# A change to a kernel

A Trainium2 kernel in raw Bass. Each change is traced through the code before it is run; then its result is given, and at the end why.

## The inputs

From the reference program:

~~~python
kernel_name = 'mk_decoder_postln_d1_seqx_r4_54f300'
~~~

The reference program's inputs, by name, type and shape:

~~~text
x: float32 [1, 2048, 256]
ctx_1024: float32 [1, 1601, 256]
L0_attn_wq: float32 [256, 256]
L0_attn_bq: float32 [256]
L0_attn_wk: float32 [256, 256]
L0_attn_bk: float32 [256]
L0_attn_wv: float32 [256, 256]
L0_attn_bv: float32 [256]
L0_attn_wo: float32 [256, 256]
L0_attn_bo: float32 [256]
L0_xattn_learnable_matrix: float32 [256, 256]
L0_ffn_shared_w1: float32 [1024, 256]
L0_ffn_shared_w2: float32 [256, 1024]
L0_ffn_experts_w1: float32 [8, 1024, 256]
L0_ffn_experts_w2: float32 [8, 256, 1024]
L0_ffn_gate_w: float32 [8, 256]
~~~

## The kernel

This version passes the check below. Parts that the changes do not touch are left out, as marked.

~~~python
import numpy as np
import concourse.bass as bass
from concourse import mybir
from contextlib import ExitStack
S = 2048
D = 256
H = 16
DH = D // H
CTX = 1601
HID = 1024
NE = 8
P = 128
DC = D // P
NT = S // P
QB = 512
NQ = S // QB
TPQ = QB // P
HC = HID // P
CT = (CTX + P - 1) // P
CLAST = CTX - (CT - 1) * P
EPS = 1e-5
NX = NE + 1
WE = 2 * DC * HID
WU = NX * WE // H
TB = 2
TW = TB * P
MAX_TILES = 2 * S // TW + NE - 1
NSLOT = MAX_TILES * TW
ROW = D + 4
BEST_SLOT, TOKEN, GATE, GATE_DIFF = range(D, ROW)
NEG = -1.0e30
WSCALE = 256.0
Q_HALF, K_HALF = (0, 0, 1), (0, 1, 0)
SLOTS = len(Q_HALF)
GROUP = P // 2
MROW = SLOTS * DH
MAX_ROWS = (MROW, GROUP + MROW)
MAX_DMAS = 16 * len(MAX_ROWS)
NSTACK = 4
QUADS = [(qb, 4 * k) for qb in range(NQ) for k in range(qb + 1)]
NQUAD = len(QUADS)
PIECES = [(t, c, min(QB, (t + 1) * P - c)) for t in range(NT) for c in range(0, (t + 1) * P, QB)]
NPIECE = len(PIECES)
VW = 32
LAST_QUAD = [max(s for s, (b, _) in enumerate(QUADS) if b == qb) for qb in range(NQ)]
STACK_DMAS = 16 * 2 * 2 * SLOTS
# ... lines 47 to 77 stand in the diff
    return 0 if group == part else 1
def form_piece(nc, bank, qstack, kstack, ident16, hide_keys, slot, n, group):
    t, c, w = PIECES[n]
    diagonal = c + w == (t + 1) * P
    rows = group_rows(group, MROW)
    mm = nc.tensor.matmul(bank[:, 0:w], qstack[rows, slot, t * P:(t + 1) * P],
                          kstack[rows, slot, c:c + w], start=True, stop=not diagonal)
    if diagonal:
        rows = group_rows(group, GROUP)
        for part, (a, b) in enumerate(((0, P), (GROUP, P))):
            copy = hide_half(group, part)
            mm = nc.tensor.matmul(bank[:, w - P + a:w - P + b], ident16[rows, copy], hide_keys[rows, copy, a:b],
                                  start=False, stop=part == 1)
    return mm
def reduce_piece(nc, X, ALU, bank, partial, n):
    t, c, w = PIECES[n]
    return nc.vector.tensor_reduce(out=partial[:, t, c // QB:c // QB + 1], in_=bank[:, 0:w], axis=X, op=ALU.max)
def load_stack(sp, qstack, kstack, q_split, k_split, h, slot, signal):
    for group in range(2):
        for s in range(SLOTS):
# ... lines 98 to 106 stand in the diff
    ACT = mybir.ActivationFunctionType
    X = mybir.AxisListType.X
    q_split = nc.dram_tensor("q_split", (2, D, S), f16).ap()
    k_split = nc.dram_tensor("k_split", (2, D, S), f16).ap()
    w_split_d = nc.dram_tensor("w_split_d", (2, P, NX * WE), f16).ap()
    sorted_x = nc.dram_tensor("sorted_x", (NSLOT, ROW), f32).ap()
    by_token = nc.dram_tensor("by_token", (3 * S + NSLOT, D), f32).ap()
    whole = ExitStack()
    with whole:
        def keep(name, shape, dt):
            return whole.enter_context(nc.sbuf_tensor(name, shape, dt))
        rows = keep("rows", [P, NT, ROW], f32)
        res = rows[:, :, 0:D]
        mats = keep("mats", [P, 2 * DC * D], f32)
        wo_split = mats[:, 0:DC * D].bitcast(f16).rearrange("p (s c n) -> p s c n", s=2, c=DC)
        xm = mats[:, DC * D:].rearrange("p (c n) -> p c n", c=DC)
        gate_split = keep("gate_split", [P, 2, DC, NE], f16)
        ident32 = keep("ident32", [P, P], f32)
# ... lines 125 to 127 left out
        with ExitStack() as two:
            attn = two.enter_context(nc.sbuf_tensor("attn", [P, NT, DH + D], f32))
            with ExitStack() as three:
                bo_rows = three.enter_context(nc.sbuf_tensor("bo_rows", [P, D], f32))
                values = three.enter_context(nc.sbuf_tensor("values", [P, H, NT, VW], f32))
                qstack = three.enter_context(nc.sbuf_tensor("qstack", [P, NSTACK, S], f16))
                kstack = three.enter_context(nc.sbuf_tensor("kstack", [P, NSTACK, S], f16))
                ident16 = three.enter_context(nc.sbuf_tensor("ident16", [P, 2, P], bf16))
                hide_keys = three.enter_context(nc.sbuf_tensor("hide_keys", [P, 2, P], bf16))
                partial = three.enter_context(nc.sbuf_tensor("partial", [P, NT, NQ], f32))
                neg_max = three.enter_context(nc.sbuf_tensor("neg_max", [P, NT], f32))
                max_row = three.enter_context(nc.sbuf_tensor("max_row", [NT, P], f16))
                hide_queries = three.enter_context(nc.sbuf_tensor("hide_queries", [P, 2, P], bf16))
                zeros16 = three.enter_context(nc.sbuf_tensor("zeros16", [P, P], bf16))
                ones16 = three.enter_context(nc.sbuf_tensor("ones16", [P, QB], bf16))
                fold = three.enter_context(nc.sbuf_tensor("fold", [P, VW], f32))
                w_scale = three.enter_context(nc.sbuf_tensor("w_scale", [P, 1], f32))
                no_token = three.enter_context(nc.sbuf_tensor("no_token", [P, 1, ROW], f32))
                stack_in = [three.enter_context(nc.semaphore(f"stack_in{n}")) for n in range(NSTACK)]
                max_in = three.enter_context(nc.semaphore("max_in"))
# ... lines 148 to 157 left out
def project(nc, f32, f16, ALU, ACT, x, xT, ctx_n, ctxT, wq, wk, wv, wo, b_qk, bv, bo, lm, gT,
# ... lines 159 to 162 left out
    with es:
        def sb(name, shape, dt):
            return es.enter_context(nc.sbuf_tensor(name, shape, dt))
        def sem(name):
            return es.enter_context(nc.semaphore(name))
        xT_sb = sb("xT_sb", [P, DC, S], f32)
        x_split = sb("x_split", [P, 2, DC, S], f16)
        w_in = sb("w_in", [P, 4, DC, D], f32)
# ... lines 171 to 182 left out
        proj = [es.enter_context(nc.psum_tensor(f"proj{i}", [P, QB], f32)) for i in range(2)]
        vps = [es.enter_context(nc.psum_tensor(f"vps{i}", [P, D], f32)) for i in range(2)]
        tps = [es.enter_context(nc.psum_tensor(f"tps{i}", [P, D], f32)) for i in range(2)]
# ... lines 186 to 188 left out
        piece_ready, piece_done = sem("piece_ready"), sem("piece_done")
        first_max_found, first_max_turned, first_max_row = sem("first_max_found"), sem("first_max_turned"), sem("first_max_row")
# ... lines 191 to 197 left out
        v_ready, v_done = sem("v_ready"), sem("v_done")
# ... lines 199 to 234 left out
        def _(act):
            nc.scalar.dma_start(b_cols[:], b_qk).then_inc(small_in, 16)
            nc.scalar.dma_start(g_in[:], gT.rearrange("(c p) n -> p c n", p=P)).then_inc(small_in, 16)
            nc.scalar.dma_start(bo_rows[:], bo.partition_broadcast(P)).then_inc(small_in, 16)
            nc.scalar.dma_start(bv_rows[:], bv.partition_broadcast(P)).then_inc(small_in, 16)
            act.wait_ge(qk_w_in, 16 * 2)
            nc.scalar.activation(w_split[:, 0:2, 0], w_in[:, 0:2], ACT.Copy).then_inc(hi_done, 1)
            def first_half_x(q):
                cols = slice(q * QB, (q + 1) * QB)
                act.wait_ge(xT_in[q], 16)
                nc.scalar.activation(x_split[:, 0, :, cols], xT_sb[:, :, cols], ACT.Copy).then_inc(hi_done, 1)
            first_half_x(0)
            act.wait_ge(small_in, 16 * 4)
            nc.scalar.activation(bq_scaled[:], b_cols[:, 0], ACT.Copy, scale=0.25).then_inc(bias_scaled, 1)
            act.wait_ge(bias_scaled, 1)
            for g in range(4 * NQ):
                if g % 4 == 0 and g // 4 + 1 < NQ:
                    first_half_x(g // 4 + 1)
                if g == OTHERS:
                    act.wait_ge(vo_w_in, 16 * 2)
                    nc.scalar.activation(w_split[:, 2, 0], w_in[:, 2], ACT.Copy).then_inc(hi_done, 1)
                    nc.scalar.activation(wo_split[:, 0], w_in[:, 3], ACT.Copy).then_inc(hi_done, 1)
                    nc.scalar.activation(gate_split[:, 0], g_in[:], ACT.Copy).then_inc(hi_done, 1)
# ... lines 258 to 261 left out
                nc.scalar.activation(qk32[:, g % 2], proj[g % 2][:], ACT.Identity,
                                     bias=bq_scaled[:, c:c + 1] if what == 0 else b_cols[:, 1, c:c + 1],
                                     scale=DH ** -0.5 if what == 0 else 1.0).then_inc(qk_copied, 1)
            for t in range(CT):
                n = P if t < CT - 1 else CLAST
                act.wait_ge(t_ready, t + 1)
                nc.scalar.activation(t_act[0:n, t], tps[t % 2][0:n], ACT.Gelu).then_inc(t_done, 1)
        @block.gpsimd
        def _(pool):
# ... lines 271 to 276 left out
            nc.gpsimd.memset(no_token[:, :, TOKEN:TOKEN + 1], 2.0 * S).then_inc(rows_zeroed, 1)
            nc.gpsimd.memset(ident32[:], 0.0).then_inc(pool_zeroed, 1)
            nc.gpsimd.memset(eps_col[:], EPS).then_inc(pool_done, 1)
            nc.gpsimd.memset(values[:, :, :, DH:VW], 0.0).then_inc(pool_zeroed, 1)
            nc.gpsimd.memset(ident16[:, 0], 0.0).then_inc(pool_zeroed, 1)
            nc.gpsimd.memset(hide_keys[:, 0], 0.0).then_inc(pool_zeroed, 1)
            nc.gpsimd.memset(hide_queries[:, 0], 0.0).then_inc(pool_zeroed, 1)
            nc.gpsimd.memset(ones_row[:], 1.0).then_inc(pool_zeroed, 1)
            nc.gpsimd.memset(partial[:], NEG * 10.0).then_inc(pool_done, 1)
            pool.wait_ge(pool_zeroed, 6)
            for row in MAX_ROWS:
                nc.gpsimd.dma_start(kstack[row:row + 1, :, :].rearrange("o n s -> o (n s)"), ones_row[:]).then_inc(stacks_set, 16)
# ... lines 289 to 294 left out
            nc.gpsimd.memset(values[:, :, :, DH:DH + 1], 1.0).then_inc(pool_done, 1)
# ... lines 296 to 300 left out
            nc.gpsimd.memset(zeros16[:], 0.0).then_inc(pool_done, 1)
            nc.gpsimd.memset(ones16[:], 1.0).then_inc(pool_done, 1)
            nc.gpsimd.memset(w_scale[:], WSCALE).then_inc(pool_done, 1)
            nc.gpsimd.memset(fold[:], 0.0).then_inc(fold_set, 1)
            for r in range(P // VW):
                pool.wait_ge(fold_set, 1 + r)
                nc.gpsimd.affine_select(out=fold[:], in_=fold[:], compare_op=ALU.not_equal, fill=1.0,
                                        base=-VW * r, pattern=[[-1, VW]], channel_multiplier=1).then_inc(fold_set, 1)
            pool.wait_ge(fold_set, 1 + P // VW)
# ... lines 310 to 313 left out
            pool.wait_ge(stacks_set, 16 * len(MAX_ROWS))
        @block.vector
        def _(dve):
            def second_half(lo, hi, whole_, n):
                dve.wait_ge(hi_done, n)
                nc.vector.tensor_tensor(lo, whole_, hi, ALU.subtract).then_inc(split_done, 1)
            def second_half_x(q):
                cols = slice(q * QB, (q + 1) * QB)
                second_half(x_split[:, 1, :, cols], x_split[:, 0, :, cols], xT_sb[:, :, cols], 2 + q)
            second_half(w_split[:, 0:2, 1], w_split[:, 0:2, 0], w_in[:, 0:2], 1)
            second_half_x(0)
            for g in range(4 * NQ):
                if g % 4 == 1 and g // 4 + 1 < NQ:
                    second_half_x(g // 4 + 1)
                if g == OTHERS + 1:
                    second_half(w_split[:, 2, 1], w_split[:, 2, 0], w_in[:, 2], 2 + NQ)
                dve.wait_ge(qk_copied, g + 1)
                if g >= 4:
                    dve.wait_ge(qk_stored[g % 4], 32 * (g // 4))
                nc.vector.tensor_copy(qk16[:, g % 4, 0], qk32[:, g % 2]).then_inc(qk_hi, 1)
                dve.wait_ge(qk_hi, g + 1)
                nc.vector.tensor_tensor(qk16[:, g % 4, 1], qk32[:, g % 2], qk16[:, g % 4, 0],
# ... lines 336 to 344 stand in the diff
                                        bv_rows[:].rearrange("p (h d) -> p h d", d=DH), ALU.add).then_inc(v_done, 1)
                if t >= VFIRST:
                    take_piece(t - VFIRST)
            for n in range(NT - VFIRST, NPIECE):
                take_piece(n)
# ... lines 350 to 356 stand in the diff
        def _(pe):
            products = [(0, 0), (0, 1), (1, 0)]
            for g in range(4 * NQ):
                q, what, c = g // 4, (g % 4) // 2, g % 2
                pe.wait_ge(split_done, 2 + q)
                if g >= 2:
                    pe.wait_ge(qk_copied, g - 1)
                n = 0
                for k in range(DC):
                    for a, b in products:
                        mm = nc.tensor.matmul(proj[g % 2][:], w_split[:, what, a, k, c * P:(c + 1) * P],
                                              x_split[:, b, k, q * QB:(q + 1) * QB], start=(n == 0), stop=(n == 5))
                        n += 1
                mm.then_inc(qk_ready, 1)
            pe.wait_ge(split_done, 2 + NQ)
# ... lines 372 to 378 stand in the diff
                        pe.wait_ge(swapped, 16 * 2 * 3)
                    if early < 2:
# ... lines 381 to 387 stand in the diff
                    pe.wait_ge(v_done, t - 1)
                n = 0
                for k in range(DC):
                    for a, b in products:
                        mm = nc.tensor.matmul(vps[t % 2][:], x_split[:, a, k, t * P:(t + 1) * P],
                                              w_split[:, 2, b, k], start=(n == 0), stop=(n == 5))
                        n += 1
                mm.then_inc(v_ready, 1)
                if t >= VFIRST:
                    next_piece()
            pe.wait_ge(ctx_in, 16 * 5)
            for t in range(CT):
                n = P if t < CT - 1 else CLAST
                if t >= 2:
                    pe.wait_ge(t_done, t - 1)
                for k in range(DC):
                    mm = nc.tensor.matmul(tps[t % 2][0:n], ctxT_sb[:, k, t * P:t * P + n], lm_sb[:, k],
# ... lines 405 to 422 stand in the diff
           no_token, sorted_x, stack_in, max_in):
    es = ExitStack()
    with es:
        def sb(name, shape, dt):
            return es.enter_context(nc.sbuf_tensor(name, shape, dt))
# ... lines 428 to 434 stand in the diff
        w_in = sb("a_w_in", [P, 2, WU], f32)
        w_out = sb("a_w_out", [P, 2, 2, WU], f16)
# ... lines 437 to 452 stand in the diff
                return [[(j, j % 2 * QB, QB) for j in half] for half in SCORE_TILES]
            return [[(j, QB - (QB - P * j) if (j, n) == (1, 0) else n * QB, QB - P * j) for n, j in enumerate(half)]
                    for half in DIAGONAL_TILES]
        def span(s, half):
            tiles = halves_of(s)[half]
            first = tiles[0][1]
            assert first + tiles[0][2] == tiles[1][1]
            return first, tiles[0][2] + tiles[1][2]
# ... lines 461 to 579 stand in the diff
                    used = group_rows(group, MROW + 1)
                    mm = nc.tensor.matmul(scores[half][:, at:at + w], kstack[used, slot, kt * P:(kt + 1) * P],
                                          qstack[used, slot, (qb + 1) * QB - w:(qb + 1) * QB],
                                          start=True, stop=not diagonal)
                    if not diagonal:
                        mm.then_inc(scores_ready, 1)
                if diagonal:
                    for part, b in enumerate((GROUP, P)):
                        for group, (j, at, w) in enumerate(halves_of(s)[half]):
                            copy, used = hide_half(group, part), group_rows(group, GROUP)
                            mm = nc.tensor.matmul(scores[half][:, at:at + b], ident16[used, copy],
# ... lines 591 to 720 stand in the diff
    with es:
        def sb(name, shape, dt):
            return es.enter_context(nc.sbuf_tensor(name, shape, dt))
        def sem(name):
            return es.enter_context(nc.semaphore(name))
        HEAD = 6
        R0, R1 = HEAD, HEAD + MAX_TILES
        NALL = S // TW + MAX_TILES
        HB = QB // TW
        NB = HC // HB
        NG = 4
        NC = S // TW
        HELD = TPQ // TB
# ... lines 734 to 739 left out
        work = sb("work", [P, 2 * 2 * DC * QB], f32)
# ... lines 741 to 756 left out
        XR, YR = 2 * NG * TB * D // 2, 2 * NG * TB * D // 2 + 2 * TB * ROW
        x_rows = region(XR, 2, TB, ROW)
        y_rows = region(YR, 2, TB, D)
        at = HELD * TB * D
        logits = region(at, NT, NE)
        key = region(at + NT * NE, NT, NE)
# ... lines 763 to 765 left out
        at = YR
        rest = region(at, NT, NE)
        above = region(at, NE, NT)
        place = region(at + NT * NE, NT, NE)
        chosen = region(at + 2 * NT * NE, 2, NT, NE)
        best = sb("best", [P, 2, NT, 1], f32)
        first = sb("first", [P, NT, 1], f32)
# ... lines 773 to 775 left out
        before = sb("before", [P, P], f32)
# ... lines 777 to 799 left out
        tps = [es.enter_context(nc.psum_tensor(f"turned{i}", [P, DC, QB], f32)) for i in range(2)]
        ops = [es.enter_context(nc.psum_tensor(f"ops{i}", [P, TPQ, D], f32)) for i in range(2)]
# ... lines 802 to 809 left out
        turned, hi_done, lo_done = sem("turned"), sem("hi_done"), sem("lo_done")
# ... lines 811 to 833 left out
        def in_turn(engine, step, first, last, ahead=0):
# ... lines 835 to 842 left out
        def rows_before(n, parity, per=16):
# ... lines 844 to 1045 left out
            def turn(n, parity):
                t = shared(n)
                if t is None:
                    pe.wait_ge(rows_in[parity], rows_before(n, parity) + 16)
                if not isinstance(n, int) or n >= 2:
                    pe.wait_ge(x_lo, n - 1)
                for c in range(DC):
                    cols = slice(c * P, (c + 1) * P)
                    for i in range(TB):
                        mm = nc.tensor.transpose(f_tps[parity][:, c, i * P:(i + 1) * P],
                                                 x_rows[:, parity, i, cols] if t is None else res[:, t * TB + i, cols], ident32[:])
                mm.then_inc(f_turned, 1)
# ... lines 1058 to 1338 left out
        first = w1.reshape(NX, HID, DC, P).transpose(3, 0, 2, 1).reshape(P, NX, WE // 2)
# ... lines 1340 to 1362 left out
~~~

## The check

Each version is built for the chip and then run in the instruction-level simulator with its race detector on. The run must end, and the outputs must be finite and agree with the reference within bounds. A version can fail by a data race, a semaphore race, a deadlock, NaN or inf, wrong values, a read of memory that it has not written, or a refusal by the build. The simulator fills memory that was never written with NaN and refuses most reads of bytes that still belong to an earlier tile.

## Change 1, to the kernel above

~~~diff
--- before.py
+++ after.py
@@ -47,31 +47,44 @@
 NRING = 3
 SCORE_TILES = ((0, 1), (2, 3))
 DIAGONAL_TILES = ((0, 3), (1, 2))
-PLACES = {4: (0, 1, 1, 2), 5: (0, 1, 1, 2, 2)}
-def ring_order(last):
+EARLY_QUADS = (NQUAD - 2, NQUAD - 1)
+FOLD_AT, TURN_AT = (1, 2), (3, 4)
+def deal_pieces():
+    load = {s: 0 for s in (*EARLY_QUADS, *range(NQUAD - 2))}
+    for s in TURN_AT:
+        load[s] += 430
+    load[EARLY_QUADS[0]] += 720
+    dealt = {s: [] for s in load}
+    for n in sorted(range(NPIECE), key=lambda n: -PIECES[n][2]):
+        s = min(load, key=load.get)
+        load[s] += PIECES[n][2] + 75
+        dealt[s].append(n)
+    return dealt
+DEALT = deal_pieces()
+EARLY_PIECES = [n for s in EARLY_QUADS for n in DEALT[s]]
+def ring_of(h):
     quads = [[[], [], []] for _ in range(NQUAD)]
-    if not last:
-        load = [[0, []] for _ in range(NQUAD - 2)]
-        for n in sorted(range(NPIECE), key=lambda n: -PIECES[n][2]):
-            least = min(load, key=lambda x: x[0])
-            least[0] += PIECES[n][2] + 64
-            least[1].append(n)
-        for s, (_, mine) in enumerate(load):
-            for k, n in enumerate(mine):
-                quads[s][PLACES[len(mine)][k]].append(("piece", n))
-        quads[NQUAD - 2][1].append(("max", 0))
-    for half in range(2):
-        quads[1 + half][1].insert(0, ("fold", half))
-        quads[3 + half][1].insert(0, ("turn", half))
+    for s in range(NQUAD):
+        g = h + (2 if s in EARLY_QUADS else 1)
+        if g < H:
+            mine = [("piece", g, n) for n in DEALT[s]]
+            quads[s] = [mine[0:1], mine[1:3], mine[3:]]
+    if h + 1 < H:
+        quads[EARLY_QUADS[0]][1].insert(0, ("max", h + 1, 0))
+    if h > 0:
+        for half in range(2):
+            quads[FOLD_AT[half]][1].insert(0, ("fold", h - 1, half))
+            quads[TURN_AT[half]][1].insert(0, ("turn", h - 1, half))
     return quads
-RING = ring_order(False)
-RING_OF_HEAD = [x for quad in RING for place in quad for x in place]
-RING_OF_LAST = [x for quad in ring_order(True) for place in quad for x in place]
-NENTRY = len(RING_OF_HEAD)
-NFIRST = NRING
+RING = [ring_of(h) for h in range(H)]
+RING_END = [(kind, H - 1, half) for kind in ("fold", "turn") for half in range(2)]
+ENTRIES = [x for quads in RING for places in quads for place in places for x in place] + RING_END
+ENTRY_AT = {x: e for e, x in enumerate(ENTRIES)}
+TAKEN = [sum(x[0] != "fold" for x in ENTRIES[0:e + 1]) for e in range(len(ENTRIES))]
+FOLDS = [sum(x[0] == "fold" for x in ENTRIES[0:e + 1]) for e in range(len(ENTRIES))]
+LAST_PIECE = {g: e for e, (kind, g, _) in enumerate(ENTRIES) if kind == "piece"}
 VFIRST = NT - 5
-NENTRIES = NFIRST + (H - 1) * NENTRY + len(RING_OF_LAST) + 4
-assert NENTRY % NRING == 0
+FIRST_PIECES = [*range(NPIECE), *EARLY_PIECES]
 def group_rows(group, rows):
     return slice(group * GROUP, group * GROUP + rows)
 def hide_half(group, part):
@@ -98,9 +111,6 @@
             at = group * GROUP + s * DH
             for dst, src, half in ((qstack, q_split, Q_HALF[s]), (kstack, k_split, K_HALF[s])):
                 sp.dma_start(dst[at:at + DH, slot, :], src[half, bass.ds(h * DH, DH), :]).then_inc(signal, 16)
-def entries_before(h, kind, n, last):
-    order = RING_OF_LAST if last else RING_OF_HEAD
-    return h * NENTRY + (NFIRST + order.index((kind, n)) + 1)
 def decoder_layer(nc, x, xT, ctx_n, ctxT, wq, wk, wv, wo, b_qk, bv, bo, lm, w_all, gT, out):
     f32, f16, bf16, u32 = mybir.dt.float32, mybir.dt.float16, mybir.dt.bfloat16, mybir.dt.uint32
     ALU = mybir.AluOpType
@@ -336,9 +346,9 @@
                                         ALU.subtract).then_inc(qk_lo, 1)
             second_half(wo_split[:, 1], wo_split[:, 0], w_in[:, 3], 3 + NQ)
             second_half(gate_split[:, 1], gate_split[:, 0], g_in[:], 4 + NQ)
-            def take_piece(n):
-                dve.wait_ge(piece_ready, n + 1)
-                reduce_piece(nc, X, ALU, proj[n % 2], partial, n).then_inc(piece_done, 1)
+            def take_piece(m):
+                dve.wait_ge(piece_ready, m + 1)
+                reduce_piece(nc, X, ALU, proj[m % 2], partial, FIRST_PIECES[m]).then_inc(piece_done, 1)
             for t in range(NT):
                 dve.wait_ge(v_ready, t + 1)
                 nc.vector.tensor_tensor(values[:, :, t, 0:DH], vps[t % 2][:].rearrange("p (h d) -> p h d", d=DH),
@@ -350,7 +360,10 @@
             dve.wait_ge(piece_done, NPIECE)
             nc.vector.tensor_reduce(out=neg_max[:], in_=partial[:], axis=X, op=ALU.max, negate=True).then_inc(first_max_found, 1)
             dve.wait_ge(first_max_turned, 1)
-            nc.vector.tensor_copy(max_row[:], proj[NPIECE % 2][0:NT, 0:P]).then_inc(first_max_row, 1)
+            nc.vector.tensor_copy(max_row[:], tps[0][0:NT, 0:P]).then_inc(first_max_row, 1)
+            dve.wait_ge(first_max_found, 1)
+            for n in range(NPIECE, len(FIRST_PIECES)):
+                take_piece(n)
             dve.wait_ge(m_ready, 1)
             nc.vector.tensor_copy(xm, mps[:]).then_inc(m_copied, 1)
         @block.tensor
@@ -372,7 +385,10 @@
             early = 0
             def next_piece():
                 nonlocal early
-                if early < NPIECE:
+                if early < len(FIRST_PIECES):
+                    slot = early // NPIECE
+                    if early == NPIECE:
+                        pe.wait_ge(stack_in[1], STACK_DMAS)
                     if early == 0:
                         pe.wait_ge(stack_in[0], STACK_DMAS)
                         pe.wait_ge(pool_done, 6)
@@ -381,7 +397,8 @@
                         pe.wait_ge(qk_copied, 4 * NQ)
                     else:
                         pe.wait_ge(piece_done, early - 1)
-                    form_piece(nc, proj[early % 2], qstack, kstack, ident16, hide_keys, 0, early, early % 2).then_inc(piece_ready, 1)
+                    form_piece(nc, proj[early % 2], qstack, kstack, ident16, hide_keys, slot,
+                               FIRST_PIECES[early], early % 2).then_inc(piece_ready, 1)
                     early += 1
             for t in range(NT):
                 if t >= 2:
@@ -405,18 +422,18 @@
                                           start=(k == 0), stop=(k == DC - 1))
                 mm.then_inc(t_ready, 1)
                 next_piece()
-            assert early + DC * CT - 2 > NPIECE
+            turn_at = NPIECE - early + 2
+            assert turn_at < DC * CT
             for c in range(DC):
                 for t in range(CT):
                     n = P if t < CT - 1 else CLAST
                     pe.wait_ge(t_done, t + 1)
                     mm = nc.tensor.matmul(mps[:, c], t_act[0:n, t, c * P:(c + 1) * P], ctx_sb[0:n, t],
                                           start=(t == 0), stop=(t == CT - 1))
-                    if early < NPIECE:
-                        next_piece()
-                    elif c == DC - 1 and t == CT - 2:
+                    if c * CT + t == turn_at:
                         pe.wait_ge(first_max_found, 1)
-                        nc.tensor.transpose(proj[NPIECE % 2][0:NT, 0:P], neg_max[:], ident32[:]).then_inc(first_max_turned, 1)
+                        nc.tensor.transpose(tps[0][0:NT, 0:P], neg_max[:], ident32[:]).then_inc(first_max_turned, 1)
+                    next_piece()
             mm.then_inc(m_ready, 1)
 def attend(nc, f32, f16, bf16, ALU, ACT, X, q_split, k_split, w_all, w_split_d, res, bo_rows, ident32, attn, values,
            qstack, kstack, ident16, hide_keys, partial, neg_max, max_row, hide_queries, zeros16, ones16, fold, w_scale,
@@ -428,7 +445,6 @@
         def sem(name):
             return es.enter_context(nc.semaphore(name))
         probs = sb("probs", [P, 2, TPQ * QB], f32)
-        v_head = sb("v_head", [P, 2, NT, VW], f32)
         acc_sb = sb("acc_sb", [P, 2, NQ, QB], f32)
         folded = sb("folded", [P, QB], f32)
         inv = sb("inv", [P, 2, 2, NQ, 1], f32)
@@ -437,16 +453,20 @@
         scores = [es.enter_context(nc.psum_tensor(f"scores{i}", [P, 2 * QB], f32)) for i in range(2)]
         ring = [es.enter_context(nc.psum_tensor(f"ring{i}", [P, QB], f32)) for i in range(NRING)]
         acc = es.enter_context(nc.psum_tensor("acc", [P, QB], f32))
-        const_done = sem("const_done")
         scores_ready, exp_done = sem("scores_ready"), sem("exp_done")
-        ring_ready, ring_done = sem("ring_ready"), sem("ring_done")
+        ring_ready, ring_done, fold_copied = sem("ring_ready"), sem("ring_done"), sem("fold_copied")
         max_found = sem("max_found")
-        v_ready, pv_done, acc_copied = sem("v_ready"), sem("pv_done"), sem("acc_copied")
+        pv_done, acc_copied = sem("pv_done"), sem("acc_copied")
         inv_ready = sem("inv_ready")
         w_loaded = [sem(f"w_loaded{n}") for n in range(2)]
         w_stored = [sem(f"w_stored{n}") for n in range(2)]
         rows_stored = sem("rows_stored")
         w_hi, w_lo, biased = sem("w_hi"), sem("w_lo"), sem("biased")
+        def wait_taken(engine, e):
+            if ENTRIES[e][0] == "fold":
+                engine.wait_ge(fold_copied, FOLDS[e])
+            else:
+                engine.wait_ge(ring_done, TAKEN[e])
         def halves_of(s):
             qb, k0 = QUADS[s]
             if k0 != qb * TPQ:
@@ -461,119 +481,90 @@
         block = es.enter_context(nc.Block())
         @block.sync
         def _(sp):
-            def load_max(slot, n):
-                sp.wait_ge(ring_done, n)
-                for row in MAX_ROWS:
-                    sp.dma_start(qstack[row:row + 1, slot, :], max_row[:, :]).then_inc(max_in, 16)
-            def load_weights(h, parity):
-                sp.dma_start(w_in[:, parity], w_all[:, bass.ds(h * WU, WU)]).then_inc(w_loaded[parity], 16)
-            def store_weights(h, parity):
-                address_first(sp, h * WU * 2)
-                sp.wait_ge(w_lo, h + 1)
-                sp.dma_start(w_split_d[:, :, bass.ds(h * WU, WU)].rearrange("a p w -> p a w"),
-                             w_out[:, parity]).then_inc(w_stored[parity], 16)
+            def load_weights(h):
+                if h >= 2:
+                    sp.wait_ge(w_lo, h - 1)
+                sp.dma_start(w_in[:, h % 2], w_all[:, h * WU:(h + 1) * WU]).then_inc(w_loaded[h % 2], 16)
             for h in range(2):
-                load_weights(h, h)
+                load_weights(h)
             sp.dma_start(sorted_x.rearrange("(t p) d -> p t d", p=P),
                          no_token[:].broadcast_to([P, NSLOT // P, ROW])).then_inc(rows_stored, 16)
-            def turn(i, last):
-                for j in range(NSTACK):
-                    if not (last and j == NSTACK - 1):
-                        load_max((j + 1) % NSTACK, entries_before(i + j, "max", 0, False))
-                    if not last:
-                        address_first(sp, (i + (j + NSTACK)) * DH * S * 2)
-                        sp.wait_ge(scores_ready, i * (4 * NQUAD) + 4 * NQUAD * (j + 1))
-                        load_stack(sp, qstack, kstack, q_split, k_split, i + (j + NSTACK), j, stack_in[j])
-                    store_weights(i + j, j % 2)
-                    if not (last and j >= NSTACK - 2):
-                        load_weights(i + (j + 2), j % 2)
-            with sp.Fori(0, H // NSTACK - 1) as k:
-                turn(k * NSTACK, False)
-            turn(H - NSTACK, True)
+            for h in range(H):
+                if h + 1 < H:
+                    sp.wait_ge(ring_done, TAKEN[ENTRY_AT["max", h + 1, 0]])
+                    for row in MAX_ROWS:
+                        sp.dma_start(qstack[row:row + 1, (h + 1) % NSTACK, :], max_row[:, :]).then_inc(max_in, 16)
+                if h + NSTACK < H:
+                    sp.wait_ge(scores_ready, 4 * NQUAD * (h + 1))
+                    load_stack(sp, qstack, kstack, q_split, k_split, h + NSTACK, h % NSTACK, stack_in[h % NSTACK])
+                sp.wait_ge(w_lo, h + 1)
+                sp.dma_start(w_split_d[:, :, h * WU:(h + 1) * WU].rearrange("a p w -> p a w"),
+                             w_out[:, h % 2]).then_inc(w_stored[h % 2], 16)
+                if h + 2 < H:
+                    load_weights(h + 2)
             for parity in range(2):
                 sp.wait_ge(w_stored[parity], 16 * (H // 2))
             sp.wait_ge(rows_stored, 16)
         @block.gpsimd
         def _(pool):
-            nc.gpsimd.memset(v_head[:, 1], 1.0).then_inc(const_done, 1)
-            nc.gpsimd.memset(acc_sb[:, 1, 0:NQ - 1], 1.0).then_inc(const_done, 1)
-            def copy_values(h, n, slot, first):
-                if not first:
-                    pool.wait_ge(pv_done, n * NQUAD - (NQUAD - 2))
-                nc.gpsimd.tensor_copy(v_head[:, slot], values[:, bass.ds(h, 1)].rearrange("p o t v -> p (o t) v")).then_inc(v_ready, 1)
-            def first_halves(k, parity):
-                if not isinstance(k, int):
-                    pool.wait_ge(w_stored[parity], k * 16)
-                pool.wait_ge(w_loaded[parity], k * 16 + 16)
-                nc.gpsimd.tensor_tensor(w_out[:, parity, 0], w_in[:, parity], w_scale[:].broadcast_to([P, WU]),
+            for h in range(H):
+                if h >= 2:
+                    pool.wait_ge(w_stored[h % 2], h // 2 * 16)
+                pool.wait_ge(w_loaded[h % 2], h // 2 * 16 + 16)
+                nc.gpsimd.tensor_tensor(w_out[:, h % 2, 0], w_in[:, h % 2], w_scale[:].broadcast_to([P, WU]),
                                         ALU.mult).then_inc(w_hi, 1)
-            copy_values(0, 0, 0, True)
-            first_halves(0, 0)
-            copy_values(1, 1, 1, False)
-            first_halves(0, 1)
-            for g in range(NQ):
-                tiles = slice(g * TPQ, (g + 1) * TPQ)
-                nc.gpsimd.tensor_tensor(res[:, tiles], res[:, tiles],
-                                        bo_rows[:].rearrange("p (o d) -> p o d", o=1).broadcast_to([P, TPQ, D]),
-                                        ALU.add).then_inc(biased, 1)
+                pool.wait_ge(w_hi, h + 1)
+                nc.gpsimd.scalar_tensor_tensor(out=w_out[:, h % 2, 1], in0=w_in[:, h % 2], scalar=WSCALE,
+                                               in1=w_out[:, h % 2, 0], op0=ALU.mult, op1=ALU.subtract).then_inc(w_lo, 1)
+                if h == 1:
+                    for g in range(NQ):
+                        tiles = slice(g * TPQ, (g + 1) * TPQ)
+                        nc.gpsimd.tensor_tensor(res[:, tiles], res[:, tiles],
+                                                bo_rows[:].rearrange("p (o d) -> p o d", o=1).broadcast_to([P, TPQ, D]),
+                                                ALU.add).then_inc(biased, 1)
             pool.wait_ge(biased, NQ)
-            with pool.Fori(1, H // 2) as k:
-                for j in range(2):
-                    copy_values(k * 2 + j, k * 2 + j, j, False)
-                    first_halves(k, j)
         @block.scalar
         def _(act):
+            def exps(h, s):
+                quad = h * NQUAD + s
+                for half in range(2):
+                    first, w = span(s, half)
+                    act.wait_ge(scores_ready, 2 * (2 * quad + half + 1))
+                    if half == 0 and quad >= 2:
+                        act.wait_ge(pv_done, quad - 1)
+                    at = half * 2 * QB + first
+                    nc.scalar.activation(probs[:, s % 2, at:at + w], scores[half][:, first:first + w],
+                                         ACT.Exp).then_inc(exp_done, 1)
+            def copy_acc(h, qb):
+                act.wait_ge(pv_done, h * NQUAD + LAST_QUAD[qb] + 1)
+                nc.scalar.activation(acc_sb[:, h % 2, qb], acc[:], ACT.Copy).then_inc(acc_copied, 1)
+            def copy_folded(h, half):
+                e = ENTRY_AT["fold", h, half]
+                act.wait_ge(ring_ready, e + 1)
+                if h > 0:
+                    act.wait_ge(ring_ready, ENTRY_AT["turn", h - 1, half] + 1)
+                cols = slice(half * QB // 2, (half + 1) * QB // 2)
+                nc.scalar.activation(folded[:, cols], ring[e % NRING][:, 0:QB // 2], ACT.Copy).then_inc(fold_copied, 1)
+            for h in range(H):
+                for s in range(NQUAD):
+                    exps(h, s)
+                    if s == 0 and h > 0:
+                        copy_acc(h - 1, NQ - 1)
+                    for qb in range(NQ - 1):
+                        if s == LAST_QUAD[qb] + 1:
+                            copy_acc(h, qb)
+                    if h > 0 and s in FOLD_AT:
+                        copy_folded(h - 1, FOLD_AT.index(s))
+            copy_acc(H - 1, NQ - 1)
             for half in range(2):
-                for j in range(2):
-                    at = (2 * half + j) * QB
-                    fill = nc.scalar.activation(probs[:, 1, at:at + QB], ones16[:], ACT.Copy)
-                fill.then_inc(exp_done, 1)
-            def copy_acc(parity, qb, quads):
-                act.wait_ge(pv_done, quads)
-                nc.scalar.activation(acc_sb[:, parity, qb], acc[:], ACT.Copy).then_inc(acc_copied, 1)
-            def head(i, j, last):
-                h = i + j
-                for s, (qb, k0) in enumerate(QUADS):
-                    for half in range(2):
-                        first, w = span(s, half)
-                        act.wait_ge(scores_ready, h * (4 * NQUAD) + 2 * (2 * s + half + 1))
-                        if half == 0:
-                            act.wait_ge(pv_done, h * NQUAD + (s + 1))
-                        at = half * 2 * QB + first
-                        nc.scalar.activation(probs[:, s % 2, at:at + w],
-                                             scores[half][:, first:first + w], ACT.Exp).then_inc(exp_done, 1)
-                    if s == 0:
-                        copy_acc((j + 1) % 2, NQ - 1, h * NQUAD + 2)
-                    for b in range(NQ - 1):
-                        if s == LAST_QUAD[b] + 1:
-                            if b == 0:
-                                act.wait_ge(inv_ready, h * 2 + 2)
-                            copy_acc(j % 2, b, h * NQUAD + (LAST_QUAD[b] + 3))
-            turns(act, head)
-            copy_acc((H - 1) % 2, NQ - 1, H * NQUAD + 2)
+                copy_folded(H - 1, half)
         @block.tensor
         def _(pe):
-            pe.wait_ge(const_done, 2)
-            def fold_half(bank, parity, half):
-                cols = slice(half * QB // 2, (half + 1) * QB // 2)
-                for b in range(NQ):
-                    mm = nc.tensor.matmul(bank[VW * b:VW * (b + 1), 0:QB // 2], fold[:], acc_sb[:, parity, b, cols],
-                                          start=True, stop=True)
-                return mm
-            def turn_half(bank, half):
-                for t in range(TPQ // 2):
-                    at = half * QB // 2 + t * P
-                    mm = nc.tensor.transpose(bank[:, t * P:(t + 1) * P], folded[:, at:at + P], ident32[:])
-                return mm
-            def turn_max(bank):
-                return nc.tensor.transpose(bank[0:NT, 0:P], neg_max[:], ident32[:])
-            nc.tensor.matmul(acc[:], zeros16[:], ones16[:], start=True, stop=False).then_inc(pv_done, 1)
-            for bank in ring:
-                mm = nc.tensor.matmul(bank[:], zeros16[:], ones16[:], start=True, stop=True)
-            mm.then_inc(ring_ready, NRING)
-            def scores_half(h, slot, s, half):
+            def scores_half(h, s, half):
                 qb, k0 = QUADS[s]
-                pe.wait_ge(exp_done, h * (2 * NQUAD) + (2 * s + half + 1))
+                quad, slot = h * NQUAD + s, h % NSTACK
+                if quad >= 1:
+                    pe.wait_ge(exp_done, 2 * (quad - 1) + half + 1)
                 diagonal = k0 == qb * TPQ
                 for group, (j, at, w) in enumerate(halves_of(s)[half]):
                     kt = k0 + j
@@ -591,130 +582,91 @@
                                                   hide_queries[used, copy, 0:b], start=False, stop=part == 1)
                             if part == 1:
                                 mm.then_inc(scores_ready, 1)
-            def weigh(h, slot, s, exps):
+            def weigh(h, s):
                 qb, k0 = QUADS[s]
-                pe.wait_ge(exp_done, exps)
+                pe.wait_ge(exp_done, 2 * (h * NQUAD + s) + 2)
                 first, last = k0 == 0, s == LAST_QUAD[qb]
-                if first:
-                    pe.wait_ge(acc_copied, h * NQ + (qb + 1))
-                    pe.wait_ge(v_ready, h + 1)
+                if first and h * NQ + qb > 0:
+                    pe.wait_ge(acc_copied, h * NQ + qb)
                 if qb == 0:
                     nc.tensor.matmul(acc[:], zeros16[:], ones16[:], start=True, stop=False)
                 for j, at, w in sorted((j, half * 2 * QB + at, w) for half in range(2) for j, at, w in halves_of(s)[half]):
-                    mm = nc.tensor.matmul(acc[VW * j:VW * (j + 1), QB - w:QB], v_head[:, slot, k0 + j],
+                    mm = nc.tensor.matmul(acc[VW * j:VW * (j + 1), QB - w:QB], values[:, h, k0 + j],
                                           probs[:, s % 2, at:at + w], start=first and qb > 0, stop=last)
                 mm.then_inc(pv_done, 1)
-            def head(i, j, last):
-                h = i + j
-                slot, next_slot = j, (j + 1) % NSTACK
+            def fold_half(bank, h, half):
+                cols = slice(half * QB // 2, (half + 1) * QB // 2)
+                pe.wait_ge(acc_copied, (h + 1) * NQ)
+                for b in range(NQ):
+                    mm = nc.tensor.matmul(bank[VW * b:VW * (b + 1), 0:QB // 2], fold[:], acc_sb[:, h % 2, b, cols],
+                                          start=True, stop=True)
+                return mm
+            def turn_half(bank, h, half):
+                pe.wait_ge(fold_copied, 2 * h + half + 1)
+                for t in range(TPQ // 2):
+                    at = half * QB // 2 + t * P
+                    mm = nc.tensor.transpose(bank[:, t * P:(t + 1) * P], folded[:, at:at + P], ident32[:])
+                return mm
+            given = [0, 0]
+            def through_ring(items):
+                for item in items:
+                    kind, g, n = item
+                    e = ENTRY_AT[item]
+                    bank = ring[e % NRING]
+                    if e >= NRING:
+                        wait_taken(pe, e - NRING)
+                    if kind == "piece":
+                        group = given.index(min(given))
+                        given[group] += PIECES[n][2]
+                        mm = form_piece(nc, bank, qstack, kstack, ident16, hide_keys, g % NSTACK, n, group)
+                    elif kind == "max":
+                        pe.wait_ge(max_found, g)
+                        mm = nc.tensor.transpose(bank[0:NT, 0:P], neg_max[:], ident32[:])
+                    elif kind == "fold":
+                        mm = fold_half(bank, g, n)
+                    else:
+                        mm = turn_half(bank, g, n)
+                    mm.then_inc(ring_ready, 1)
+            for h in range(H):
                 pe.wait_ge(max_in, h * MAX_DMAS + MAX_DMAS)
-                if not last:
-                    pe.wait_ge(stack_in[next_slot], (i // NSTACK + 1 + (j + 1) // NSTACK) * STACK_DMAS
-                               if isinstance(i, int) else i * (STACK_DMAS // NSTACK) + (1 + (j + 1) // NSTACK) * STACK_DMAS)
-                order = ring_order(last)
-                entry = 0
-                given = [0, 0]
-                def through_ring(items):
-                    nonlocal entry, given
-                    for kind, n in items:
-                        bank = ring[(NFIRST + entry) % NRING]
-                        pe.wait_ge(ring_done, h * NENTRY + (NFIRST + entry - NRING + 1))
-                        if kind == "piece":
-                            group = given.index(min(given))
-                            given[group] += PIECES[n][2]
-                            mm = form_piece(nc, bank, qstack, kstack, ident16, hide_keys, next_slot, n, group)
-                        elif kind == "max":
-                            pe.wait_ge(max_found, h + 1)
-                            mm = turn_max(bank)
-                        elif kind == "fold":
-                            pe.wait_ge(acc_copied, h * NQ + 1)
-                            mm = fold_half(bank, (j + 1) % 2, n)
-                        else:
-                            pe.wait_ge(ring_done, entries_before(h, "fold", n, last))
-                            mm = turn_half(bank, n)
-                        mm.then_inc(ring_ready, 1)
-                        entry += 1
                 for s in range(NQUAD):
-                    scores_half(h, slot, s, 0)
-                    given = [w for _, _, w in halves_of(s)[0]]
-                    through_ring(order[s][0])
-                    scores_half(h, slot, s, 1)
-                    given = [w for _, _, w in halves_of(s)[1]]
-                    through_ring(order[s][1])
-                    if s == 0:
-                        weigh(None, (j + 1) % 2, NQUAD - 1, h * (2 * NQUAD) + 2)
-                    else:
-                        weigh(h, j % 2, s - 1, h * (2 * NQUAD) + (2 * s + 2))
-                    through_ring(order[s][2])
-            turns(pe, head)
-            weigh(None, (H - 1) % 2, NQUAD - 1, H * 2 * NQUAD + 2)
-            pe.wait_ge(acc_copied, H * NQ + 1)
-            for k in range(4):
-                kind, half, bank = k // 2, k % 2, ring[(NENTRIES - 4 + k) % NRING]
-                pe.wait_ge(ring_done, NENTRIES - 4 + k - NRING + 1)
-                if kind == 0:
-                    fold_half(bank, (H - 1) % 2, half).then_inc(ring_ready, 1)
-                else:
-                    pe.wait_ge(ring_done, NENTRIES - 4 + half + 1)
-                    turn_half(bank, half).then_inc(ring_ready, 1)
+                    ahead = h + (2 if s in EARLY_QUADS else 1)
+                    if ahead < H and s in (0, EARLY_QUADS[0]):
+                        pe.wait_ge(stack_in[ahead % NSTACK], (ahead // NSTACK + 1) * STACK_DMAS)
+                    for half in range(2):
+                        scores_half(h, s, half)
+                        given[:] = [w for _, _, w in halves_of(s)[half]]
+                        through_ring(RING[h][s][half])
+                    if h * NQUAD + s > 0:
+                        weigh(*divmod(h * NQUAD + s - 1, NQUAD))
+                    through_ring(RING[h][s][2])
+            weigh(H - 1, NQUAD - 1)
+            through_ring(RING_END)
         @block.vector
         def _(dve):
-            def find_max():
-                nc.vector.tensor_reduce(out=neg_max[:], in_=partial[:], axis=X, op=ALU.max,
-                                        negate=True).then_inc(max_found, 1)
-            def copy_max(bank):
-                nc.vector.tensor_copy(max_row[:], bank[0:NT, 0:P]).then_inc(ring_done, 1)
-            def copy_folded(bank, half):
-                nc.vector.tensor_copy(folded[:, half * QB // 2:(half + 1) * QB // 2], bank[:, 0:QB // 2]).then_inc(ring_done, 1)
-            def norm_half(bank, col, n, half):
+            def norm_half(bank, h, half):
                 turned = bank[:, 0:TPQ // 2 * P].rearrange("p (t b v) -> p t b v", t=TPQ // 2, b=NQ)
                 tiles = attn[:].rearrange("p (b t) d -> p t b d", t=TPQ)[:, half * TPQ // 2:(half + 1) * TPQ // 2]
                 nc.vector.reciprocal(inv[:, half], turned[:, :, :, DH:DH + 1]).then_inc(inv_ready, 1)
-                dve.wait_ge(inv_ready, n + 4)
-                nc.vector.tensor_tensor(tiles[:, :, :, bass.ds(col, DH)], turned[:, :, :, 0:DH],
+                dve.wait_ge(inv_ready, 2 * h + half + 1)
+                nc.vector.tensor_tensor(tiles[:, :, :, (h + 1) * DH:(h + 2) * DH], turned[:, :, :, 0:DH],
                                         inv[:, half].broadcast_to([P, TPQ // 2, NQ, DH]), ALU.mult).then_inc(ring_done, 1)
-            nc.vector.memset(inv[:], 1.0).then_inc(inv_ready, 4)
-            dve.wait_ge(inv_ready, 4)
-            dve.wait_ge(ring_ready, NFIRST)
-            nc.vector.tensor_copy(folded[:, 0:1], ring[0][:, 0:1]).then_inc(ring_done, NRING)
-            def head(i, j, last):
-                h = i + j
-                order = RING_OF_LAST if last else RING_OF_HEAD
-                for entry, (kind, n) in enumerate(order):
-                    bank = ring[(NFIRST + entry) % NRING]
-                    if kind == "max":
-                        dve.wait_ge(ring_done, h * NENTRY + (NFIRST + entry))
-                        find_max()
-                    dve.wait_ge(ring_ready, h * NENTRY + (NFIRST + entry + 1))
-                    if kind == "piece":
-                        reduce_piece(nc, X, ALU, bank, partial, n).then_inc(ring_done, 1)
-                    elif kind == "max":
-                        dve.wait_ge(max_in, h * MAX_DMAS + MAX_DMAS)
-                        copy_max(bank)
-                    elif kind == "fold":
-                        copy_folded(bank, n)
-                    else:
-                        norm_half(bank, h * DH, h * 2 + (n + 1), n)
-                dve.wait_ge(w_hi, h + 1)
-                nc.vector.scalar_tensor_tensor(out=w_out[:, j % 2, 1], in0=w_in[:, j % 2], scalar=WSCALE,
-                                               in1=w_out[:, j % 2, 0], op0=ALU.mult, op1=ALU.subtract).then_inc(w_lo, 1)
-            turns(dve, head)
-            for k in range(4):
-                kind, half, bank = k // 2, k % 2, ring[(NENTRIES - 4 + k) % NRING]
-                dve.wait_ge(ring_ready, NENTRIES - 4 + k + 1)
-                if kind == 0:
-                    copy_folded(bank, half)
+            for e, (kind, g, n) in enumerate(ENTRIES):
+                bank = ring[e % NRING]
+                if kind == "fold":
+                    continue
+                dve.wait_ge(ring_ready, e + 1)
+                if kind == "piece":
+                    reduce_piece(nc, X, ALU, bank, partial, n).then_inc(ring_done, 1)
+                    if e == LAST_PIECE[g]:
+                        dve.wait_ge(ring_done, TAKEN[e])
+                        nc.vector.tensor_reduce(out=neg_max[:], in_=partial[:], axis=X, op=ALU.max,
+                                                negate=True).then_inc(max_found, 1)
+                elif kind == "max":
+                    dve.wait_ge(max_in, g * MAX_DMAS)
+                    nc.vector.tensor_copy(max_row[:], bank[0:NT, 0:P]).then_inc(ring_done, 1)
                 else:
-                    norm_half(bank, H * DH, H * 2 + half + 1, half)
-def address_first(engine, address):
-    if not isinstance(address, int):
-        engine.to_reg(address)
-def turns(engine, head):
-    with engine.Fori(0, H // NSTACK - 1) as k:
-        for j in range(NSTACK):
-            head(k * NSTACK, j, False)
-    for j in range(NSTACK):
-        head(H - NSTACK, j, j == NSTACK - 1)
+                    norm_half(bank, g, n)
 def finish(nc, f32, f16, u32, ALU, ACT, X, rows, res, attn, mats, wo_split, xm, gate_split, ident32, eps_col, w_split_d,
            weights, slot_of, column_of, sorted_x, by_token, out):
     es = ExitStack()
~~~

### Trace

1. Hunks in order.
 - Constants: `PLACES` and `ring_order` go. `deal_pieces`, `DEALT`, `EARLY_PIECES`, `ring_of`, `ENTRIES`, `TAKEN`, `FOLDS`, `LAST_PIECE` and `FIRST_PIECES` come.
 - `entries_before` goes.
 - `project`, vector: `take_piece(m)` reduces `FIRST_PIECES[m]` from `proj[m % 2]`. The turned maximum is read from `tps[0]`. A loop takes pieces `NPIECE` to `len(FIRST_PIECES)`.
 - `project`, tensor: `next_piece` runs to `len(FIRST_PIECES)`, with stack slot 1 for the tail. The transpose moves to `tps[0]` at `turn_at`.
 - `attend`: `v_head`, `const_done` and `v_ready` go, and `fold_copied` comes. Weights are unrolled on sync, and their second halves move to gpsimd. The scalar engine copies folds. PE and vector walk `ENTRIES`. Dummy fills go.
 - `address_first` and `turns` go.

2. Sizes. `QUADS` has 1+2+3+4 = 10 entries, so `EARLY_QUADS` = (8, 9). `PIECES`: t 0..3 give one each, 4..7 two, 8..11 three, 12..15 four, so `NPIECE` = 4+8+12+16 = 40. Widths: 28 pieces of 512 and four each of 384, 256 and 128.

3. `deal_pieces` by hand. Start loads: quad 8 at 720, quads 3 and 4 at 430, the rest at 0; key order 8, 9, 0..7.
 - A 512 piece costs 587. Quads 9,0,1,2,5,6,7 go to 587 and 3,4 to 1017 (9 pieces dealt). The seven go to 1174 except that 3, 4 and 8 wait, since 587 < 720 (16 dealt). Quad 8 goes to 1307 (17), 3 and 4 to 1604 (19), the seven to 1761 (26), 8 to 1894 (27), 3 to 2191 (28).
 - Order check: before the second pass the starting zeros come first, then 430, then 587. That matches.
 - 384 costs 459: quad 4 to 2063, then 9, 0, 1 to 2220. 256 costs 331: 2, 5, 6, 7 to 2092. 128 costs 203: 8 to 2097, 4 to 2266, 2 and 5 to 2295.
 - Counts for quads 0..9: 4,4,5,3,4,5,4,4,3,4, sum 40. `EARLY_PIECES` has 3+4 = 7 entries, and `FIRST_PIECES` has 47.

4. Does PE in `project` form all 47? Each call of `next_piece` forms at most one. The call sites are:
 - `if t >= VFIRST: next_piece()`, `VFIRST` = 11, t = 11..15: 5 calls.
 - After `mm.then_inc(t_ready, 1)`: `CT` = (1601+127)//128 = 13, so 13 calls and `early` = 18.
 - In the `mps` loop, once for each (c, t): `DC * CT` = 26 calls.
 The total is 44. After the loop comes `mm.then_inc(m_ready, 1)` and then `def attend`. The original line numbers 372 to 422 are all accounted for by printed text, so no further call is hidden there.

5. Does the order within those 26 trips work? `turn_at` = 40 - 18 + 2 = 24, and `assert turn_at < DC * CT` holds. Trip 0 forms index 18. Trip 21 forms 39. Trip 22 forms index 40 after `stack_in[1]` and `piece_done` ≥ 39. Trip 23 forms 41 after `piece_done` ≥ 40. At trip 24 PE waits `first_max_found`; the vector engine has taken 40 pieces and reduces `partial`, so that passes. The transpose goes to `tps[0]`, whose last tile t = 12 was read before `t_done` reached 13, and PE has waited for that. Trip 24 forms 42 after `piece_done` ≥ 41, and trip 25 forms 43 after ≥ 42. `early` ends at 44 and `piece_ready` at 44.

6. What does the vector engine wait for? `for n in range(NPIECE, len(FIRST_PIECES)): take_piece(n)` runs n = 40..46 with `dve.wait_ge(piece_ready, m + 1)`. n = 43 needs 44 and is met. n = 44 needs 45. The only printed increment of `piece_ready` is in `next_piece`. PE has no further call, so the value stays at 44. The vector engine never reaches `dve.wait_ge(m_ready, 1)` and the block cannot finish. The old version formed exactly 40 pieces through `if early < NPIECE`, which 44 chances cover. Seven extra pieces overrun them by three.

7. Could the count of early pieces be 4 or fewer? Quad 9 alone took three 512 pieces (587, 1174, 1761) and one 384. Quad 8 took two 512 pieces. Five are certain even without the small ones, so the shortfall stands.

8. Remaining places: the `attend` ring. The fold for h-1 in quad 1 waits `acc_copied` ≥ 4h. `copy_acc(h - 1, NQ - 1)` at s = 0 waits `pv_done` ≥ 10h, which `weigh` of the previous quad 9 gives in s = 0. The entry three after a fold waits `fold_copied`. In quad 1 place 1 holds the fold and two pieces, so the third follower comes in place 2, after `weigh(h, 0)`, and the scalar engine can pass `exps(h, 1)` and `copy_acc(h, 0)`. No cycle there.

9. `partial` across heads. After the last piece of head h+1 the reduction into `neg_max` reads `partial`, and the first piece of head h+2 in quad 8 place 0 then writes `partial` with only `ring_ready` waited on, and PE has not waited `max_found` for it. This is a write after a read on one strict-FIFO engine. The Trainium skill's VectorE page reports a same-engine read-after-write as unsafe without a semaphore, but does not settle this direction. It stays an open, lesser risk, and it lies in `attend`, after the stalled block.

10. Gpsimd weights. `w_hi` ≥ h+1 is waited before the second half reads `w_out[:, h % 2, 0]`. Reuse waits `w_stored` at `h // 2 * 16`, and reload of `w_in` waits `w_lo` ≥ h-1, which covers head h-2. All operands are in SBUF, so the no-PSUM rule for gpsimd is kept. Whether the builder takes `scalar_tensor_tensor` on gpsimd, the Trainium skill does not say. The fold copy from PSUM is on the scalar engine, which may read it.

11. `max_row` is copied for head g after `max_in` ≥ 32g, which covers the row loads of heads 0..g-1. That closes. `values` replaces `v_head` and was written in `project`, before this block.

12. Ranking. The missing three increments of `piece_ready` are certain on every schedule and come in the first block. The `partial` overwrite is only possible and comes later. The forecast is that the vector engine waits for ever on `piece_ready` ≥ 45, a hang.

Verdict before the run: it deadlocks (chance of passing: 3 in 100).

### Result

The version was refused by the build.

~~~text
ValueError: I-1303: Engine Pool is invalid for TensorScalarPtr instruction. Must be DVE. A scalar_tensor_tensor runs only on the Vector engine (DVE), and the compiler refuses the program. Use nc.vector.scalar_tensor_tensor
  line 1312, in kernel: decoder_layer(nc, out=out, **args)
  line 162, in decoder_layer: attend(nc, f32, f16, bf16, ALU, ACT, X, q_split, k_split, w_all, w_split_d, res, bo_rows, ident32,
  line 508, in attend: @block.gpsimd
  line 517, in _: nc.gpsimd.scalar_tensor_tensor(out=w_out[:, h % 2, 1], in0=w_in[:, h % 2], scalar=WSCALE,
~~~

## Trying a fix

The build stops at line 517: `nc.gpsimd.scalar_tensor_tensor`, lowered as TensorScalarPtr, is refused on Pool. Change 1 set this off by moving the line that forms `w_out[:, h % 2, 1]` from vector to gpsimd. A repair must give WSCALE*w minus the first half without this instruction. Two `tensor_tensor` calls keep the work on gpsimd: one scales `w_in` in place after `w_hi` shows the first half read it, the other subtracts; `w_hi` then counts two per head. No other printed gpsimd line has this call. The refusal hid two faults. Steps 4 to 7 count 44 calls of `next_piece` against 47 pieces; a loop after `m_ready` forms the remaining three. The change also deleted `address_first`, which left-out lines of `finish` still call; it returns.

~~~diff
--- before.py
+++ after.py
@@ -436,4 +436,6 @@
                     next_piece()
             mm.then_inc(m_ready, 1)
+            while early < len(FIRST_PIECES):
+                next_piece()
 def attend(nc, f32, f16, bf16, ALU, ACT, X, q_split, k_split, w_all, w_split_d, res, bo_rows, ident32, attn, values,
            qstack, kstack, ident16, hide_keys, partial, neg_max, max_row, hide_queries, zeros16, ones16, fold, w_scale,
@@ -514,7 +516,10 @@
                 nc.gpsimd.tensor_tensor(w_out[:, h % 2, 0], w_in[:, h % 2], w_scale[:].broadcast_to([P, WU]),
                                         ALU.mult).then_inc(w_hi, 1)
-                pool.wait_ge(w_hi, h + 1)
-                nc.gpsimd.scalar_tensor_tensor(out=w_out[:, h % 2, 1], in0=w_in[:, h % 2], scalar=WSCALE,
-                                               in1=w_out[:, h % 2, 0], op0=ALU.mult, op1=ALU.subtract).then_inc(w_lo, 1)
+                pool.wait_ge(w_hi, 2 * h + 1)
+                nc.gpsimd.tensor_tensor(w_in[:, h % 2], w_in[:, h % 2], w_scale[:].broadcast_to([P, WU]),
+                                        ALU.mult).then_inc(w_hi, 1)
+                pool.wait_ge(w_hi, 2 * h + 2)
+                nc.gpsimd.tensor_tensor(w_out[:, h % 2, 1], w_in[:, h % 2], w_out[:, h % 2, 0],
+                                        ALU.subtract).then_inc(w_lo, 1)
                 if h == 1:
                     for g in range(NQ):
@@ -668,4 +673,7 @@
                 else:
                     norm_half(bank, g, n)
+def address_first(engine, address):
+    if not isinstance(address, int):
+        engine.to_reg(address)
 def finish(nc, f32, f16, u32, ALU, ACT, X, rows, res, attn, mats, wo_split, xm, gate_split, ident32, eps_col, w_split_d,
            weights, slot_of, column_of, sorted_x, by_token, out):
~~~

Scaling by 256 is exact barring overflow, so both halves keep their values. The reload of `w_in` still waits for `w_lo`, which follows the in-place write. Pieces 44 to 46 bring `piece_ready` to 47, and each waits for `piece_done` on its bank. `address_first` comes back unchanged. Open risks are the unguarded `partial` overwrite of step 9 and left-out lines, such as the order of the loads into stack 1. A pass is likelier than not. Chance of passing: 70 in 100.

The patched version failed with a data race.

~~~text
RaceCondition: Single-core race (core 0)
WRITE(partial) without proper synchronization with prior op READ(partial) which is DVE instruction #140, but this WRITE is only synchronized with DVE instructions through #139.
Prior Instruction I-6932 : DVE TensorReduce wait:S[ring_done]>=33 out=[dt.float32@neg_max_set:[[16, 128], [1, 16]]] in=[dt.float32@partial_set:[[64, 128], [4, 16], [1, 4]]] op=AluOpType.max axis=AxisListType.X negate=True  update:S[max_found]++1
Current Instruction I-6934 : DVE TensorReduce wait:S[ring_ready]>=34 out=[dt.float32@partial_set+49:[[64, 128], [1, 1]]] in=[dt.float32@ring0_set:[[512, 128], [1, 512]]] op=AluOpType.max axis=AxisListType.X  update:S[ring_done]++1
~~~

### A second try, on top of the first

The earlier faults are gone: the build succeeds and the run has reached `attend`. A hidden fault, left open by step 9, now shows. Head 1 has 40 - 7 = 33 pieces there, so I-6932, waiting for `ring_done` 33, is its reduction of `partial` into `neg_max`. I-6934, waiting for `ring_ready` 34, is entry 33: quad 8's first piece of head 2, writing `partial` at 49 = 12*4 + 1. Change 1 puts that piece before `max`, so PE forms it without waiting for `max_found`. The vector engine's other waits reach only instruction #139, while the read is #140. A repair must make the overwrite wait for that read. Waiting for `max_found` at g right after the reduction covers every head, as `project` does with `first_max_found`; the new order of pieces stays.

~~~diff
--- before.py
+++ after.py
@@ -668,4 +668,5 @@
                         nc.vector.tensor_reduce(out=neg_max[:], in_=partial[:], axis=X, op=ALU.max,
                                                 negate=True).then_inc(max_found, 1)
+                        dve.wait_ge(max_found, g)
                 elif kind == "max":
                     dve.wait_ge(max_in, g * MAX_DMAS)
~~~

`LAST_PIECE` has keys 1 to 15 in order, so after head g's reduction `max_found` reaches exactly g and the wait ends. It depends on the preceding vector instruction alone and adds no cycle. The same wait orders successive writes of `neg_max`. Reuse of `inv` is covered by the `ring_done` wait at each last piece, and `max_row` by `max_in`. What remains is a fault in later code, such as left-out lines of `finish` that the change may affect. Chance of passing: 80 in 100.

The patched version passed the check.

The run confirms that the four mended places together pass the check; the patched version was not run on a chip. The three of the first try were not tested apart; the two patched versions differ by the `max_found` wait alone. The cure of the refusal keeps the second halves on gpsimd, with one more compute instruction and one more wait a head. "The refusal hid two faults": the race was a third. That `finish` calls `address_first` rests on left-out lines. The `ring_done` wait at a last piece does not cover `inv` for head 15, since no piece comes between the turns of heads 14 and 15. There PE forms `("turn", 15, 0)` only after `wait_taken` on the entry three before, `("turn", 14, 1)`, and the vector engine waits for its `ring_ready`.

## Why change 1 failed

The deciding rule comes from the build: a `scalar_tensor_tensor` is issued only on the Vector engine. The removed code issued it as `nc.vector.scalar_tensor_tensor`, and that protected it.

The rule for the data race comes from the race detector: a write that follows a read of the same bytes on the vector engine needs a wait that covers the read, or an explicit drain between them. In the removed code PE waited for `max_found` before the `max` transpose, and the next head's pieces came after it.

On a chip. The build refuses this version, so no program exists and nothing reaches a chip.

The trace in hindsight. Step 10 met the deciding line and left open whether the builder takes `scalar_tensor_tensor` on gpsimd. Step 12 then dropped the doubt from its ranking. A build refusal comes before any run, so it outranks a hang in the simulator. The diff showed the sign: this operation changes engine from `nc.vector` to `nc.gpsimd`, while the gpsimd arithmetic on these weights in the removed code is a plain `tensor_tensor`.

Steps 4 to 7 stand by the printed code, with 44 calls against 47 pieces. The patched version forms the last three after `m_ready`; the hang itself was not run.

Step 9 found the `partial` overwrite but kept it as a lesser risk, and step 12 called it only possible. The run after the first try reported it as a data race. The vector engine's order alone did not satisfy the detector; the first-max code in `project` shows the wait that was missing, `dve.wait_ge(first_max_found, 1)`.

To carry over. When a change moves an instruction to another engine, settle first whether that engine may issue that very operation. Carry an open doubt of this kind into the ranking ahead of any run-time fault, because the build decides first. Where a change lets a write follow a read of the same bytes on the vector engine, look for a wait that covers the read, directly or through another engine's semaphore, or for an explicit drain between them.
